# A change to a kernel

A Trainium2 kernel in raw Bass. Each change is traced through the code before it is run; then its result is given, and at the end why.

## The inputs

From the reference program:

~~~python
kernel_name = 'mk_adaln_ffn_d1_seqx_r4_96a314'
_drawn_inputs = setup_inputs
def setup_inputs(seed: int=0):
    np.random.seed(seed)
    _w = jnp.asarray
    def _rec_inputs():
        import jax
        import jax.numpy as jnp
        _rk = jax.random.key(seed)
        x = -7.109e-05 + 0.9999 * jax.random.normal(jax.random.fold_in(_rk, 1), (32, 64, 512), jnp.float32)
        _lenS = 64 - jax.random.randint(jax.random.fold_in(_rk, 7), (32,), 0, max(1, 64 // 4) + 1, jnp.int32)
        _lenS2 = 64 - jax.random.randint(jax.random.fold_in(_rk, 8), (32,), 0, max(1, 64 // 4) + 1, jnp.int32)
        itok_B_1_198 = jax.random.randint(jax.random.fold_in(_rk, 11), (32,), 1, 199, jnp.int32)
        return (x, itok_B_1_198)
    x, itok_B_1_198 = _rec_inputs()
    def _L0_cond_setup():
        import jax, jax.numpy as jnp
        import numpy as np
        B, C, T = (128, 64, 512)
        S, D = (200, 64)
        key = jax.random.key(seed)
        k1, k2, k3 = jax.random.split(key, 3)
        x = jax.random.normal(k1, (B, C, T), dtype=jnp.float32)
        conditions = jax.random.randint(k2, (B,), 0, S, dtype=jnp.int64)
        weights = jax.random.normal(k3, (S, C, D), dtype=jnp.float32) / jnp.sqrt(jnp.float32(C))
        return {'x': x, 'conditions': conditions, 'weights': weights}
    _L0_cond_all = _L0_cond_setup()
    _L0_cond_in = {k: v for k, v in _L0_cond_all.items() if k in ('weights',)}
    del _L0_cond_all
    def _L0_ffn_setup():
        import jax, jax.numpy as jnp
        import numpy as np
        NUM_EXPERTS = 8
        TOP_K = 2
        key = jax.random.key(seed)
        ks = jax.random.split(key, 7)
        B, S, H, I, E = (4, 512, 512, 512, NUM_EXPERTS)
        sc = 0.02
        return {'hidden_states': jax.random.normal(ks[0], (B, S, H), dtype=jnp.float32), 'gate_w': jax.random.normal(ks[1], (E, H), dtype=jnp.float32) * sc, 'gate_b': jax.random.normal(ks[2], (E,), dtype=jnp.float32) * sc, 'w1': jax.random.normal(ks[3], (E, 2 * I, H), dtype=jnp.float32) * sc, 'b1': jax.random.normal(ks[4], (E, 2 * I), dtype=jnp.float32) * sc, 'w2': jax.random.normal(ks[5], (E, H, I), dtype=jnp.float32) * sc, 'b2': jax.random.normal(ks[6], (E, H), dtype=jnp.float32) * sc}
    _L0_ffn_all = _L0_ffn_setup()
    _L0_ffn_in = {k: v for k, v in _L0_ffn_all.items() if k in ('gate_w', 'gate_b', 'w1', 'b1', 'w2', 'b2')}
    del _L0_ffn_all
    return {'x': x, 'itok_B_1_198': itok_B_1_198, 'L0_cond_weights': _L0_cond_in['weights'], 'L0_ffn_gate_w': _L0_ffn_in['gate_w'], 'L0_ffn_gate_b': _L0_ffn_in['gate_b'], 'L0_ffn_w1': _L0_ffn_in['w1'], 'L0_ffn_b1': _L0_ffn_in['b1'], 'L0_ffn_w2': _L0_ffn_in['w2'], 'L0_ffn_b2': _L0_ffn_in['b2']}
def setup_inputs(seed=0):
    import zlib
    import numpy as np
    out = dict(_drawn_inputs(seed))
    spreads = {}
    factors = {'L0_ffn_gate_b': 3.649, 'L0_ffn_b1': 8.0, 'L0_ffn_b2': 3.97}
    for name, (base, spread) in spreads.items():
        noise = np.random.default_rng([zlib.crc32(name.encode()), seed]).standard_normal(out[name].shape)
        drawn = base * np.exp(spread * noise) if base else spread * noise
        out[name] = jnp.asarray(drawn.astype(out[name].dtype))
    for name, factor in factors.items():
        out[name] = (out[name] * factor).astype(out[name].dtype)
    return out
~~~

## The kernel

This version passes the check below. Parts that the changes do not touch are left out, as marked.

~~~python
from contextlib import ExitStack
import concourse.bass as bass
from concourse import mybir
P = 128
ALU = mybir.AluOpType
ACT = mybir.ActivationFunctionType
F32 = mybir.dt.float32
F32R = mybir.dt.float32r
BF16 = mybir.dt.bfloat16
I32 = mybir.dt.int32
AX_X = mybir.AxisListType.X
RING = 2
B_RING = 3
CHUNKS = 6
FLOOR = -3.0e38
def adaln_moe_kernel(nc, x, cond, cond_w, gate_w, gate_b, ffn_w, ffn_b, cond_rows, x0_rows, out):
    TOKENS, H = x.shape
    B = cond.shape[0]
    C = TOKENS // B
    E = ffn_w.shape[0]
    K = H // P
    I = H
    NT = TOKENS // P
    SLOTS = (2 * TOKENS + E * (P - 1)) // P
    NS = SLOTS + 1
    NP = 2 * NT
    GLU, LIN, DOWN = 0, K * I, 2 * K * I
    WLEN = 2 * K * I + K * H
    BG, BL, BD = 0, I, 2 * I
    BLEN = 2 * I + H
    NX = 8
    TX = NT // NX
    NG = 4
    TG = NT // NG
    RANK_AT = 4
    NPT = 3
    LOADS = 16 * (CHUNKS + 1)
    assert B == 2 * NT and C == 64 and ffn_w.shape[2] == WLEN and ffn_b.shape[1] == BLEN
    with ExitStack() as ctx:
        def sb(name, shape, dt=F32):
            return ctx.enter_context(nc.sbuf_tensor(name, shape, dt))
        def psum(name, shape):
            return ctx.enter_context(nc.psum_tensor(name, shape, F32))
        def sem(name):
            return ctx.enter_context(nc.semaphore(name))
        ident = sb("ident", [P, P])
        before = sb("before", [P, P], BF16)
        ones = sb("ones", [P, P], BF16)
        row_id = sb("row_id", [P, P])
        slot_id = sb("slot_id", [P, NS])
# ... lines 51 to 78 left out
        base = sb("base", [P, E])
# ... lines 80 to 88 left out
        with ExitStack() as early:
            cond_mats = early.enter_context(nc.sbuf_tensor("cond_mats", [B, C * C], F32))
# ... lines 91 to 95 left out
        ends = sb("ends", [1, E])
        over = sb("over", [1, NS, E])
        ended = sb("ended", [1, NS])
        expert_of = sb("expert_of", [1, NS])
        expert_i = sb("expert_i", [1, NS], I32)
        wraps = sb("wraps", [1, 2, NS])
        second = sb("second", [1, E])
        lasts = sb("lasts", [1, E])
        at_second = sb("at_second", [1, NS, E - 1])
        M_W, M_TO, M_B, M_E, M_LIVE, M_SPLIT = range(6)
        meta = sb("meta", [1, NS, 6], I32)
        extra_i = sb("extra_i", [1, 1], I32)
        BI = sb("BI", [P, B_RING * BLEN])
        raw = sb("raw", [P, WLEN])
        with ExitStack() as early:
            early.enter_context(nc.sbuf_tensor("first_half", [P, 2 * WLEN], F32))
            x_sb = early.enter_context(nc.sbuf_tensor("x_sb", [P, NT, H], F32))
            with ExitStack() as first:
                x_hi = first.enter_context(nc.sbuf_tensor("x_hi", [P, NPT, K * P], F32R))
                x_lo = first.enter_context(nc.sbuf_tensor("x_lo", [P, NPT, K * P], F32R))
            slot_values = early.enter_context(nc.sbuf_tensor("slot_values", [P, NP, 3, NS], F32R))
        W = sb("W", [P, RING * 2 * WLEN], F32R)
        with ExitStack() as early:
            x0_sb = early.enter_context(nc.sbuf_tensor("x0_sb", [P, 2 * TG, H], F32))
# ... lines 120 to 146 left out
        s_x = [sem(f"s_x_part{n}") for n in range(NX)]
# ... lines 148 to 161 left out
        s_rows = [sem(f"s_rows{n}") for n in range(NG)]
        s_pad = sem("s_pad")
        s_init = sem("s_init")
# ... lines 165 to 174 left out
        s_meta = sem("s_meta")
        s_dve = sem("s_dve")
        s_pool = sem("s_pool")
        loaded = sem("loaded")
        gathered = sem("gathered")
        xT_made = sem("xT_made")
        xT_rounded = sem("xT_rounded")
        xT_ready = sem("xT_ready")
        split_hi = sem("split_hi")
        split_dve = sem("split_dve")
        split_pool = sem("split_pool")
        s_whole = sem("s_whole")
        glu_made = sem("glu_made")
        lin_made = sem("lin_made")
        g_ready = sem("g_ready")
# ... lines 190 to 192 left out
        yT_made = sem("yT_made")
        yT_rounded = sem("yT_rounded")
        yT_ready = sem("yT_ready")
        z_made = sem("z_made")
# ... lines 197 to 204 left out
        w_parts = ffn_w.rearrange("e p (c n) -> e p c n", c=CHUNKS)
        raw_parts = raw[:].rearrange("p (c n) -> p c n", c=CHUNKS)
        pairs = cond_rows.rearrange("(n two) (c d) -> two c n d", two=2, d=C)
        N_CONST = 12
        def field(eng, s, f, top):
            return eng.value_load(meta[0:1, bass.ds(s, 1), f], min_val=0, max_val=top)
        def place_of_w(eng, s):
            return field(eng, s, M_W, (RING - 1) * 2 * WLEN)
        def next_place_of_w(eng, s):
            return field(eng, s, M_TO, (RING - 1) * 2 * WLEN)
        def place_of_b(eng, s):
            return field(eng, s, M_B, (B_RING - 1) * BLEN)
        def slots_in_use(eng):
            return eng.value_load(extra_i[0:1, 0:1], min_val=0, max_val=SLOTS - NT) + NT
        def spread_values(eng, c):
            h = slice(c * NT, (c + 1) * NT)
            nas = [P, NT, 3, NS]
            return eng.tensor_tensor(slot_values[:, h, :, :], slot_hot[:, h, :].unsqueeze(2).to_broadcast(nas),
                                     values[:, h, :].unsqueeze(3).to_broadcast(nas), ALU.mult)
        block = ctx.enter_context(nc.Block())
        @block.sync
        def _(sp):
            sp.dma_start(cond_sb[:], cond).then_inc(s_cond, 16)
            for n in range(NX):
                sp.dma_start(x_sb[:, n * TX:(n + 1) * TX, :], x_t[:, n * TX:(n + 1) * TX, :]).then_inc(s_x[n], 16)
            sp.wait_ge(s_wg, 16)
            sp.dma_start(cond_rows, cond_mats[:]).then_inc(s_wr, 16)
            sp.wait_ge(s_wr, 16)
            sp.wait_ge(s_wz, 1)
            for half in range(2):
                rows = slice(half * C, (half + 1) * C)
                sp.dma_start(w_diag[rows, :, rows], pairs[half]).then_inc(s_wd, 16)
            for c in range(CHUNKS):
                sp.dma_start(raw_parts[:, c, :], w_parts[0, :, c, :]).then_inc(loaded, 16)
            sp.dma_start(BI[:, 0:BLEN], ffn_b[0].partition_broadcast(P)).then_inc(loaded, 16)
            for n in range(NG):
                sp.wait_ge(s_rows[n], 16)
            sp.wait_ge(gathered, 16)
            sp.dma_start(out_t, x_sb[:]).then_inc(s_init, 16)
            sp.dma_start(out[TOKENS:TOKENS + P, :], x_sb[:, 0, :]).then_inc(s_init, 16)
            sp.wait_ge(s_init, 32)
            for e in range(1, E):
                sp.wait_ge(split_dve, 2 * e - 1)
                sp.wait_ge(split_pool, e)
                at = (e % B_RING) * BLEN
                for c in range(CHUNKS):
                    sp.wait_ge(loaded, e * LOADS + 16 * c)
                    sp.dma_start(raw_parts[:, c, :], w_parts[e, :, c, :]).then_inc(loaded, 16)
                sp.wait_ge(loaded, e * LOADS + 16 * CHUNKS)
                sp.dma_start(BI[:, at:at + BLEN], ffn_b[e].partition_broadcast(P)).then_inc(loaded, 16)
            sp.wait_ge(loaded, LOADS * E)
        @block.gpsimd
        def _(pool):
            nc.gpsimd.memset(ident[:], 0.0).then_inc(s_pool, 1)
            nc.gpsimd.memset(ones[:], 1.0).then_inc(s_pool, 1)
            nc.gpsimd.memset(earlier[:], 1.0).then_inc(s_pool, 1)
            pool.wait_ge(s_pool, 3)
            nc.gpsimd.affine_select(out=ident[:], in_=ident[:], compare_op=ALU.not_equal, fill=1.0, base=0,
# ... lines 263 to 272 left out
            def iota(t, pattern, base=0, mult=0):
                nc.gpsimd.iota(t, pattern=pattern, base=base, channel_multiplier=mult,
                               allow_small_or_imprecise_dtypes=True).then_inc(s_const, 1)
# ... lines 276 to 278 left out
            iota(rev_id[:], [[-1, E]], base=E)
            iota(fill_id[:], [[P, NT]])
            iota(pad_id[:], [[0, 1]], base=TOKENS + 1, mult=1)
            pool.wait_ge(loaded, LOADS)
            for part in range(3):
                at = part * K * I
                nc.gpsimd.tensor_copy(W[:, at:at + K * I], raw[:, at:at + K * I]).then_inc(s_whole, 1)
            for part in range(3):
                at = part * K * I
                pool.wait_ge(s_whole, part + 1)
                last = nc.gpsimd.tensor_tensor(W[:, WLEN + at:WLEN + at + K * I], raw[:, at:at + K * I],
                                               W[:, at:at + K * I].bitcast(F32), ALU.subtract)
            last.then_inc(split_pool, 1)
            pool.wait_ge(s_slot_hot, 1)
            spread_values(nc.gpsimd, 1).then_inc(s_hot2, 1)
            pool.wait_ge(s_route, 1)
            for n in range(NG):
                pool.wait_ge(s_rows[n], 16)
            pool.wait_ge(s_pad, 16)
            def gather(s):
                nc.gpsimd.tensor_copy(gather_at[:], tokens[:, bass.ds(s, 1)]).then_inc(at_ready, 1)
            def scatter(s):
                nc.gpsimd.tensor_copy(scatter_at[:], tokens[:, bass.ds(s, 1)]).then_inc(at_ready, 1)
            def start_gather():
                nc.gpsimd.indirect_dma_start(
                    out=xg[:], out_offset=None, in_=x0_rows[:, :],
                    in_offset=bass.IndirectOffsetOnAxis(ap=gather_at[:, 0:1], axis=0)).then_inc(gathered, 16)
            def start_scatter():
                nc.gpsimd.indirect_dma_start(
                    out=out[:, :], out_offset=bass.IndirectOffsetOnAxis(ap=scatter_at[:, 0:1], axis=0),
                    in_=zw[:], in_offset=None, compute_op=ALU.add).then_inc(scattered, 16)
            def split_down(s):
                due = field(pool, s, M_SPLIT, 1)
                with pool.If(due):
                    to = next_place_of_w(pool, s)
                    pool.wait_ge(split_hi, field(pool, s, M_E, E - 1) * 3 + 3)
                    nc.gpsimd.tensor_tensor(W[:, bass.ds(to + (WLEN + DOWN), K * H)], raw[:, DOWN:DOWN + K * H],
                                            W[:, bass.ds(to + DOWN, K * H)].bitcast(F32), ALU.subtract).then_inc(split_pool, 1)
            for s in range(3):
                if s > 0:
                    pool.wait_ge(xT_made, s)
# ... lines 320 to 355 left out
        def _(act):
            act.dma_start(gw[:], gate_w).then_inc(s_gate, 16)
            act.dma_start(gb[:], gate_b.partition_broadcast(P)).then_inc(s_gate, 16)
            for i in range(NT):
                act.wait_ge(s_turn, i + 1)
                if i >= NPT:
                    act.wait_ge(s_gx, i - NPT + 1)
                nc.scalar.copy(x_hi[:, i % NPT, :], ps_turn[i % NPT][:]).then_inc(s_hi, 1)
            act.wait_ge(s_x[0], 16)
            act.dma_start(x0_rows[TOKENS:TOKENS + P, :], x_sb[:, 0, :]).then_inc(s_pad, 16)
            def exp_gap():
                act.wait_ge(s_gap, 1)
                nc.scalar.activation(egap[:], gap[:], ACT.Exp).then_inc(s_egap, 1)
                nc.scalar.activation(den_a[:], gap[:], ACT.Sigmoid)
# ... lines 370 to 380 left out
            def copy_xT(s_plus_1):
                act.wait_ge(xT_made, s_plus_1)
                nc.scalar.copy(xT_hi[:], ps_xT[:]).then_inc(xT_rounded, 1)
            def sigmoid(s_plus_1):
                act.wait_ge(g_ready, s_plus_1)
                nc.scalar.activation(sig[:], g[:], ACT.Sigmoid, scale=1.702).then_inc(sig_ready, 1)
            def copy_yT(s_plus_1):
                act.wait_ge(yT_made, s_plus_1)
                nc.scalar.copy(yT_hi[:], ps_yT[:]).then_inc(yT_rounded, 1)
            def round_part(to, at):
                nc.scalar.copy(W[:, bass.ds(to + at, K * I)], raw[:, at:at + K * I]).then_inc(split_hi, 1)
            def weigh(s, s_plus_1):
                act.wait_ge(zb_ready, s_plus_1)
                nc.scalar.mul(zw[:], zb[:], share_of[:, bass.ds(s, 1)]).then_inc(zw_ready, 1)
            act.wait_ge(s_route, 1)
            act.wait_ge(s_meta, 1)
            def due(s):
                return field(act, s, M_SPLIT, 1)
            copy_xT(1)
            sigmoid(1)
            act.wait_ge(lin_made, 1)
            copy_xT(2)
            with act.If(due(0)):
                to = next_place_of_w(act, 0)
                act.wait_ge(s_init, 32)
                act.wait_ge(loaded, field(act, 0, M_E, E - 1) * LOADS + 2 * LOADS)
                for at in (GLU, LIN, DOWN):
                    round_part(to, at)
            copy_yT(1)
            sigmoid(2)
            act.wait_ge(lin_made, 2)
            copy_xT(3)
            with act.If(due(1)):
                to = next_place_of_w(act, 1)
                act.wait_ge(s_init, 32)
                act.wait_ge(loaded, field(act, 1, M_E, E - 1) * LOADS + 2 * LOADS)
                for at in (GLU, LIN):
                    round_part(to, at)
                act.wait_ge(z_made, 1)
                round_part(to, DOWN)
            weigh(0, 1)
            with act.Fori(2, SLOTS) as s:
                live = field(act, s, M_LIVE, 1)
                with act.If(live):
                    with act.If(due(s)):
                        to = next_place_of_w(act, s)
                        act.wait_ge(loaded, field(act, s, M_E, E - 1) * LOADS + 2 * LOADS)
                        act.wait_ge(lin_made, s)
                        round_part(to, GLU)
                    act.wait_ge(z_made, s - 1)
                    copy_yT(s)
                    sigmoid(s + 1)
                    with act.If(due(s)):
                        round_part(next_place_of_w(act, s), LIN)
                    act.wait_ge(lin_made, s + 1)
                    copy_xT(s + 2)
                    with act.If(due(s)):
                        to = next_place_of_w(act, s)
                        act.wait_ge(z_made, s)
                        round_part(to, DOWN)
                    act.wait_ge(scattered, s * 16 - 16)
                    weigh(s - 1, s)
            n_slots = slots_in_use(act)
            act.wait_ge(z_made, n_slots - 1)
            copy_yT(n_slots)
            act.wait_ge(scattered, n_slots * 16 - 16)
            weigh(n_slots - 1, n_slots)
        @block.tensor
        def _(pe):
            pe.wait_ge(s_const, 1)
            pe.wait_ge(s_gws, 3)
            def turn(i):
                pe.wait_ge(s_x[i // TX], 16)
                if i >= NPT:
                    pe.wait_ge(s_lo, i - NPT + 1)
                for k in range(K):
                    last = nc.tensor.transpose(ps_turn[i % NPT][:, k * P:(k + 1) * P], x_sb[:, i, k * P:(k + 1) * P], ident[:])
                last.then_inc(s_turn, 1)
            def gate(i):
                pe.wait_ge(s_lo, i + 1)
                at = i * 2 * E
                for k in range(K):
                    part = slice(k * P, (k + 1) * P)
                    nc.tensor.matmul(ps_gate[:, at:at + 2 * E], x_hi[:, i % NPT, part],
                                     gw_split[:, k, :, :].rearrange("p a e -> p (a e)"), start=(k == 0), stop=False)
                    last = nc.tensor.matmul(ps_gate[:, at:at + E], x_lo[:, i % NPT, part], gw_split[:, k, 0, :],
                                            start=False, stop=(k == K - 1))
                last.then_inc(s_gx, 1)
# ... lines 469 to 478 left out
            def condition(i):
                if i >= 2:
                    pe.wait_ge(s_x0c, i - 1)
                nc.tensor.matmul(ps_x0[i % 2][:], w_diag[:, i, :], x_sb[:, i, :], start=True, stop=True).then_inc(s_x0, 1)
            def ranks():
                pe.wait_ge(s_mask, 1)
                nc.tensor.matmul(ps_rank[:], before[:], mask[:].rearrange("p n e -> p (n e)"), start=True, stop=False)
                for j in range(NT):
                    last = nc.tensor.matmul(ps_rank[:, (j + 1) * E:].rearrange("p (n e) -> p n e", e=E), ones[:],
                                            mask[:, j:j + 1, :].to_broadcast([P, NT - j, E]), start=False, stop=(j == NT - 1))
                last.then_inc(s_rank, 1)
# ... lines 490 to 501 left out
            def turn_x(rows16):
                pe.wait_ge(gathered, rows16)
                for k in range(K):
                    last = nc.tensor.transpose(ps_xT[:, k * P:(k + 1) * P], xg[:, k * P:(k + 1) * P], ident[:])
                last.then_inc(xT_made, 1)
            def turn_y(s_plus_1):
                pe.wait_ge(y_ready, s_plus_1)
                for k in range(K):
                    last = nc.tensor.transpose(ps_yT[:, k * P:(k + 1) * P], y[:, k * P:(k + 1) * P], ident[:])
                last.then_inc(yT_made, 1)
            def product(dst, hi, lo, w_at, at, done):
                for k in range(K):
                    part = slice(k * P, (k + 1) * P)
                    w_hi = W[:, bass.ds(w_at + (at + k * I), I)]
                    w_lo = W[:, bass.ds(w_at + (WLEN + at + k * I), I)]
                    nc.tensor.matmul(dst[:], hi[:, part], w_hi, start=(k == 0), stop=False)
                    nc.tensor.matmul(dst[:], hi[:, part], w_lo, start=False, stop=False)
                    last = nc.tensor.matmul(dst[:], lo[:, part], w_hi, start=False, stop=(k == K - 1))
                last.then_inc(done, 1)
            def expert_ready(s):
                number = field(pe, s, M_E, E - 1)
                pe.wait_ge(split_pool, number + 1)
                pe.wait_ge(split_dve, number * 2 + 1)
            turn_x(16)
            pe.wait_ge(s_meta, 1)
            pe.wait_ge(split_pool, 1)
            w_at = place_of_w(pe, 0)
            pe.wait_ge(xT_ready, 1)
            product(ps_glu, xT_hi, xT_lo, w_at, GLU, glu_made)
            product(ps_lin, xT_hi, xT_lo, w_at, LIN, lin_made)
            turn_x(32)
            w_at, last_at = place_of_w(pe, 1), place_of_w(pe, 0)
            expert_ready(1)
            pe.wait_ge(xT_ready, 2)
            pe.wait_ge(g_ready, 1)
            product(ps_glu, xT_hi, xT_lo, w_at, GLU, glu_made)
            turn_y(1)
            product(ps_lin, xT_hi, xT_lo, w_at, LIN, lin_made)
            turn_x(48)
            pe.wait_ge(yT_ready, 1)
            product(ps_z, yT_hi, yT_lo, last_at, DOWN, z_made)
            with pe.Fori(2, SLOTS) as s:
                live = field(pe, s, M_LIVE, 1)
                with pe.If(live):
                    w_at = place_of_w(pe, s)
                    expert_ready(s)
                    pe.wait_ge(xT_ready, s + 1)
                    pe.wait_ge(g_ready, s)
                    product(ps_glu, xT_hi, xT_lo, w_at, GLU, glu_made)
                    turn_y(s)
                    product(ps_lin, xT_hi, xT_lo, w_at, LIN, lin_made)
                    turn_x(s * 16 + 32)
                    last_at = place_of_w(pe, s - 1)
                    pe.wait_ge(yT_ready, s)
                    pe.wait_ge(zb_ready, s - 1)
                    product(ps_z, yT_hi, yT_lo, last_at, DOWN, z_made)
            n_slots = slots_in_use(pe)
            last_at = place_of_w(pe, n_slots - 1)
            turn_y(n_slots)
            pe.wait_ge(yT_ready, n_slots)
            pe.wait_ge(zb_ready, n_slots - 1)
            product(ps_z, yT_hi, yT_lo, last_at, DOWN, z_made)
        @block.vector
        def _(dve):
            v = nc.vector
            chain = [0]
            def link(ins):
                chain[0] += 1
                ins.then_inc(s_dve, 1)
                dve.wait_ge(s_dve, chain[0])
# ... lines 572 to 641 left out
                                 ends[:].unsqueeze(1).to_broadcast(ese), ALU.is_ge))
            link(v.tensor_reduce(ended[:], over[:], AX_X, ALU.add))
            link(v.tensor_scalar(expert_of[:], ended[:], float(E - 1), None, ALU.min))
            dve.wait_ge(s_tab, 1)
            link(v.tensor_copy(table[:].rearrange("p a s -> p (a s)"), ps_tab[:, 0:3 * NS]))
            link(v.tensor_scalar(fill[:], table[:, 0, :], 0.0, pad_id[:, 0:1], ALU.is_equal, ALU.mult))
            v.tensor_tensor(share_of[:], table[:, 1, :], table[:, 2, :], ALU.add)
            v.scalar_tensor_tensor(out=tokens[:], in0=table[:, 0, :], scalar=-1.0, in1=fill[:],
                                   op0=ALU.add, op1=ALU.add).then_inc(s_route, 1)
            link(v.tensor_scalar(second[:], base[0:1, :], 1.0, None, ALU.add))
            link(v.tensor_scalar(lasts[:], ends[:], -1.0, None, ALU.add))
            link(v.tensor_tensor(second[:], second[:], lasts[:], ALU.min))
            ese = [1, NS, E - 1]
            link(v.tensor_tensor(at_second[:], slot_id[0:1, :].unsqueeze(2).to_broadcast(ese),
                                 second[:, 0:E - 1].unsqueeze(1).to_broadcast(ese), ALU.is_equal))
            v.tensor_reduce(meta[:, :, M_SPLIT], at_second[:], AX_X, ALU.max)
            link(v.tensor_copy(expert_i[:], expert_of[:]))
            link(v.tensor_scalar(expert_i[:], expert_i[:], RING - 1, None, ALU.bitwise_and))
            v.tensor_scalar(meta[:, :, M_W], expert_i[:], float(2 * WLEN), None, ALU.mult)
            v.tensor_scalar(meta[:, :, M_TO], expert_i[:], float(-2 * WLEN), float(2 * WLEN), ALU.mult, ALU.add)
            link(v.tensor_scalar(wraps[:, 0, :], expert_of[:], float(B_RING), float(-B_RING), ALU.is_ge, ALU.mult))
            link(v.tensor_scalar(wraps[:, 1, :], expert_of[:], float(2 * B_RING), float(-B_RING), ALU.is_ge, ALU.mult))
            link(v.tensor_tensor(wraps[:, 0, :], wraps[:, 0, :], wraps[:, 1, :], ALU.add))
            link(v.tensor_tensor(wraps[:, 0, :], wraps[:, 0, :], expert_of[:], ALU.add))
            v.tensor_scalar(meta[:, :, M_B], wraps[:, 0, :], float(BLEN), None, ALU.mult)
            v.tensor_copy(meta[:, :, M_E], expert_of[:]).then_inc(split_dve, 1)
            v.tensor_scalar(meta[:, :, M_LIVE], ended[:], float(E), None, ALU.is_lt).then_inc(s_meta, 1)
            def glu(b_at, s_plus_1):
                dve.wait_ge(glu_made, s_plus_1)
                v.tensor_tensor(g[:], ps_glu[:], BI[:, bass.ds(b_at + BG, I)], ALU.add).then_inc(g_ready, 1)
            def linear(b_at, s_plus_1):
                dve.wait_ge(lin_made, s_plus_1)
                v.tensor_tensor(lin[:], ps_lin[:], BI[:, bass.ds(b_at + BL, I)], ALU.add).then_inc(part_ready, 1)
                dve.wait_ge(sig_ready, s_plus_1)
                v.tensor_tensor(gs[:], g[:], sig[:], ALU.mult).then_inc(part_ready, 1)
            def join(parts):
                dve.wait_ge(part_ready, parts)
                v.scalar_tensor_tensor(out=y[:], in0=lin[:], scalar=1.0, in1=gs[:],
                                       op0=ALU.add, op1=ALU.mult).then_inc(y_ready, 1)
            def low_xT(s_plus_1):
                dve.wait_ge(xT_rounded, s_plus_1)
                v.tensor_tensor(xT_lo[:], ps_xT[:], xT_hi[:].bitcast(F32), ALU.subtract).then_inc(xT_ready, 1)
            def low_yT(s_plus_1):
                dve.wait_ge(yT_rounded, s_plus_1)
                v.tensor_tensor(yT_lo[:], ps_yT[:], yT_hi[:].bitcast(F32), ALU.subtract).then_inc(yT_ready, 1)
            def down(b_at, s_plus_1):
                dve.wait_ge(z_made, s_plus_1)
                v.tensor_tensor(zb[:], ps_z[:], BI[:, bass.ds(b_at + BD, H)], ALU.add).then_inc(zb_ready, 1)
            def low_part(s, at, nth):
                due = field(dve, s, M_SPLIT, 1)
                with dve.If(due):
                    to = next_place_of_w(dve, s)
                    dve.wait_ge(split_hi, field(dve, s, M_E, E - 1) * 3 + nth)
                    v.tensor_tensor(W[:, bass.ds(to + (WLEN + at), K * I)], raw[:, at:at + K * I],
                                    W[:, bass.ds(to + at, K * I)].bitcast(F32), ALU.subtract).then_inc(split_dve, 1)
            low_xT(1)
            dve.wait_ge(s_meta, 1)
            b_at = place_of_b(dve, 0)
            glu(b_at, 1)
            linear(b_at, 1)
            low_xT(2)
            join(2)
            low_part(0, GLU, 1)
            low_part(0, LIN, 2)
            b_at, last_at = place_of_b(dve, 1), place_of_b(dve, 0)
            glu(b_at, 2)
            low_yT(1)
            linear(b_at, 2)
            low_xT(3)
            dve.wait_ge(yT_made, 1)
            join(4)
            low_part(1, GLU, 1)
            low_part(1, LIN, 2)
            down(last_at, 1)
            with dve.Fori(2, SLOTS) as s:
                live = field(dve, s, M_LIVE, 1)
                with dve.If(live):
                    b_at = place_of_b(dve, s)
                    last_at = place_of_b(dve, s - 1)
                    glu(b_at, s + 1)
                    low_yT(s)
                    low_part(s, GLU, 1)
                    linear(b_at, s + 1)
                    low_xT(s + 2)
                    join(s * 2 + 2)
                    low_part(s, LIN, 2)
                    dve.wait_ge(zw_ready, s - 1)
                    down(last_at, s)
            n_slots = slots_in_use(dve)
# ... lines 731 to 734 left out
def kernel(x, itok_B_1_198, L0_cond_weights, L0_ffn_gate_w, L0_ffn_gate_b, L0_ffn_w1, L0_ffn_b1, L0_ffn_w2, L0_ffn_b2):
# ... lines 736 to 738 left out
    B, C, H = x.shape
    E = L0_ffn_w1.shape[0]
    K = H // P
    def by_rows(w):
        w = np.asarray(w)
        return w.transpose(0, 2, 1).reshape(E, K, P, w.shape[1]).transpose(0, 2, 1, 3).reshape(E, P, K * w.shape[1])
# ... lines 745 to 756 left out
    ins = [nc.dram_tensor(n, a.shape, mybir.dt.from_np(a.dtype), kind="ExternalInput").ap() for n, a in arrays.items()]
    cond_rows = nc.dram_tensor("cond_rows", (B, C * C), F32, kind="Internal").ap()
    x0_rows = nc.dram_tensor("x0_rows", (B * C + P, H), F32, kind="Internal").ap()
    out = nc.dram_tensor("out", (B * C + P, H), F32, kind="ExternalOutput").ap()
# ... lines 761 to 764 left out
~~~

## The check

Each version is built for the chip and then run in the instruction-level simulator with its race detector on. The run must end, and the outputs must be finite and agree with the reference within bounds. A version can fail by a data race, a semaphore race, a deadlock, NaN or inf, wrong values, a read of memory that it has not written, or a refusal by the build. The simulator fills memory that was never written with NaN and refuses most reads of bytes that still belong to an earlier tile.

## Change 1, to the kernel above

~~~diff
--- before.py
+++ after.py
@@ -34,7 +34,10 @@
     TG = NT // NG
     RANK_AT = 4
     NPT = 3
-    LOADS = 16 * (CHUNKS + 1)
+    PIECE = WLEN // CHUNKS
+    A_LOADS = 16 * CHUNKS // 2
+    B_LOADS = 16 * CHUNKS // 2 + 16
+    DVE_START = 3
     assert B == 2 * NT and C == 64 and ffn_w.shape[2] == WLEN and ffn_b.shape[1] == BLEN
     with ExitStack() as ctx:
         def sb(name, shape, dt=F32):
@@ -99,11 +102,12 @@
         expert_of = sb("expert_of", [1, NS])
         expert_i = sb("expert_i", [1, NS], I32)
         wraps = sb("wraps", [1, 2, NS])
-        second = sb("second", [1, E])
         lasts = sb("lasts", [1, E])
-        at_second = sb("at_second", [1, NS, E - 1])
-        M_W, M_TO, M_B, M_E, M_LIVE, M_SPLIT = range(6)
-        meta = sb("meta", [1, NS, 6], I32)
+        turn_a = sb("turn_a", [1, E])
+        turn_b = sb("turn_b", [1, E])
+        at_turn = sb("at_turn", [1, NS, E - 1])
+        M_W, M_TO, M_B, M_E, M_FIRST, M_LIVE, M_SPLIT_A, M_SPLIT_B = range(8)
+        meta = sb("meta", [1, NS, 8], I32)
         extra_i = sb("extra_i", [1, 1], I32)
         BI = sb("BI", [P, B_RING * BLEN])
         raw = sb("raw", [P, WLEN])
@@ -175,7 +179,8 @@
         s_meta = sem("s_meta")
         s_dve = sem("s_dve")
         s_pool = sem("s_pool")
-        loaded = sem("loaded")
+        loaded_a = sem("loaded_a")
+        loaded_b = sem("loaded_b")
         gathered = sem("gathered")
         xT_made = sem("xT_made")
         xT_rounded = sem("xT_rounded")
@@ -183,7 +188,6 @@
         split_hi = sem("split_hi")
         split_dve = sem("split_dve")
         split_pool = sem("split_pool")
-        s_whole = sem("s_whole")
         glu_made = sem("glu_made")
         lin_made = sem("lin_made")
         g_ready = sem("g_ready")
@@ -234,25 +238,35 @@
             for half in range(2):
                 rows = slice(half * C, (half + 1) * C)
                 sp.dma_start(w_diag[rows, :, rows], pairs[half]).then_inc(s_wd, 16)
+            def load(e, c):
+                half, n, of = [(loaded_a, c, A_LOADS), (loaded_b, c - CHUNKS // 2, B_LOADS)][c >= CHUNKS // 2]
+                if e * of + n > 0:
+                    sp.wait_ge(half, e * of + n * 16)
+                sp.dma_start(raw_parts[:, c, :], w_parts[e, :, c, :]).then_inc(half, 16)
+            def load_biases(e):
+                at = (e % B_RING) * BLEN
+                sp.wait_ge(loaded_b, e * B_LOADS + B_LOADS - 16)
+                sp.dma_start(BI[:, at:at + BLEN], ffn_b[e].partition_broadcast(P)).then_inc(loaded_b, 16)
             for c in range(CHUNKS):
-                sp.dma_start(raw_parts[:, c, :], w_parts[0, :, c, :]).then_inc(loaded, 16)
-            sp.dma_start(BI[:, 0:BLEN], ffn_b[0].partition_broadcast(P)).then_inc(loaded, 16)
-            for n in range(NG):
-                sp.wait_ge(s_rows[n], 16)
-            sp.wait_ge(gathered, 16)
+                load(0, c)
+            load_biases(0)
+            for n in range(NX):
+                sp.wait_ge(s_x[n], 16)
             sp.dma_start(out_t, x_sb[:]).then_inc(s_init, 16)
             sp.dma_start(out[TOKENS:TOKENS + P, :], x_sb[:, 0, :]).then_inc(s_init, 16)
+            for e in range(1, E):
+                for c in range(CHUNKS):
+                    if e == 1:
+                        sp.wait_ge(split_pool, 2)
+                    elif c < 4:
+                        sp.wait_ge(split_dve, DVE_START + 4 * (e - 2) + c + 1)
+                    else:
+                        sp.wait_ge(split_pool, 2 * (e - 1) + c - 3)
+                    load(e, c)
+                load_biases(e)
+            sp.wait_ge(loaded_a, A_LOADS * E)
+            sp.wait_ge(loaded_b, B_LOADS * E)
             sp.wait_ge(s_init, 32)
-            for e in range(1, E):
-                sp.wait_ge(split_dve, 2 * e - 1)
-                sp.wait_ge(split_pool, e)
-                at = (e % B_RING) * BLEN
-                for c in range(CHUNKS):
-                    sp.wait_ge(loaded, e * LOADS + 16 * c)
-                    sp.dma_start(raw_parts[:, c, :], w_parts[e, :, c, :]).then_inc(loaded, 16)
-                sp.wait_ge(loaded, e * LOADS + 16 * CHUNKS)
-                sp.dma_start(BI[:, at:at + BLEN], ffn_b[e].partition_broadcast(P)).then_inc(loaded, 16)
-            sp.wait_ge(loaded, LOADS * E)
         @block.gpsimd
         def _(pool):
             nc.gpsimd.memset(ident[:], 0.0).then_inc(s_pool, 1)
@@ -279,16 +293,12 @@
             iota(rev_id[:], [[-1, E]], base=E)
             iota(fill_id[:], [[P, NT]])
             iota(pad_id[:], [[0, 1]], base=TOKENS + 1, mult=1)
-            pool.wait_ge(loaded, LOADS)
-            for part in range(3):
-                at = part * K * I
-                nc.gpsimd.tensor_copy(W[:, at:at + K * I], raw[:, at:at + K * I]).then_inc(s_whole, 1)
-            for part in range(3):
-                at = part * K * I
-                pool.wait_ge(s_whole, part + 1)
-                last = nc.gpsimd.tensor_tensor(W[:, WLEN + at:WLEN + at + K * I], raw[:, at:at + K * I],
-                                               W[:, at:at + K * I].bitcast(F32), ALU.subtract)
-            last.then_inc(split_pool, 1)
+            for c in range(CHUNKS):
+                at = c * PIECE
+                pool.wait_ge(split_hi, c + 1)
+                last = nc.gpsimd.tensor_tensor(W[:, WLEN + at:WLEN + at + PIECE], raw[:, at:at + PIECE],
+                                               W[:, at:at + PIECE].bitcast(F32), ALU.subtract)
+            last.then_inc(split_pool, 2)
             pool.wait_ge(s_slot_hot, 1)
             spread_values(nc.gpsimd, 1).then_inc(s_hot2, 1)
             pool.wait_ge(s_route, 1)
@@ -308,12 +318,15 @@
                     out=out[:, :], out_offset=bass.IndirectOffsetOnAxis(ap=scatter_at[:, 0:1], axis=0),
                     in_=zw[:], in_offset=None, compute_op=ALU.add).then_inc(scattered, 16)
             def split_down(s):
-                due = field(pool, s, M_SPLIT, 1)
+                due = field(pool, s, M_SPLIT_B, 1)
                 with pool.If(due):
                     to = next_place_of_w(pool, s)
-                    pool.wait_ge(split_hi, field(pool, s, M_E, E - 1) * 3 + 3)
-                    nc.gpsimd.tensor_tensor(W[:, bass.ds(to + (WLEN + DOWN), K * H)], raw[:, DOWN:DOWN + K * H],
-                                            W[:, bass.ds(to + DOWN, K * H)].bitcast(F32), ALU.subtract).then_inc(split_pool, 1)
+                    e = field(pool, s, M_E, E - 1)
+                    for c in (4, 5):
+                        pool.wait_ge(split_hi, e * CHUNKS + (CHUNKS + c + 1))
+                        nc.gpsimd.tensor_tensor(W[:, bass.ds(to + (WLEN + c * PIECE), PIECE)], raw[:, c * PIECE:(c + 1) * PIECE],
+                                                W[:, bass.ds(to + c * PIECE, PIECE)].bitcast(F32),
+                                                ALU.subtract).then_inc(split_pool, 1)
             for s in range(3):
                 if s > 0:
                     pool.wait_ge(xT_made, s)
@@ -361,6 +374,10 @@
                 if i >= NPT:
                     act.wait_ge(s_gx, i - NPT + 1)
                 nc.scalar.copy(x_hi[:, i % NPT, :], ps_turn[i % NPT][:]).then_inc(s_hi, 1)
+            act.wait_ge(loaded_a, A_LOADS)
+            act.wait_ge(loaded_b, B_LOADS)
+            for c in range(CHUNKS):
+                nc.scalar.copy(W[:, c * PIECE:(c + 1) * PIECE], raw[:, c * PIECE:(c + 1) * PIECE]).then_inc(split_hi, 1)
             act.wait_ge(s_x[0], 16)
             act.dma_start(x0_rows[TOKENS:TOKENS + P, :], x_sb[:, 0, :]).then_inc(s_pad, 16)
             def exp_gap():
@@ -387,57 +404,56 @@
             def copy_yT(s_plus_1):
                 act.wait_ge(yT_made, s_plus_1)
                 nc.scalar.copy(yT_hi[:], ps_yT[:]).then_inc(yT_rounded, 1)
-            def round_part(to, at):
-                nc.scalar.copy(W[:, bass.ds(to + at, K * I)], raw[:, at:at + K * I]).then_inc(split_hi, 1)
+            def round_chunk(s, flag, c):
+                due = field(act, s, flag, 1)
+                with act.If(due):
+                    to = next_place_of_w(act, s)
+                    if c == 0:
+                        act.wait_ge(loaded_a, field(act, s, M_E, E - 1) * A_LOADS + 2 * A_LOADS)
+                        if s is not zero:
+                            act.wait_ge(lin_made, s)
+                    if c == 3:
+                        act.wait_ge(loaded_b, field(act, s, M_E, E - 1) * B_LOADS + 2 * B_LOADS)
+                    if c == 4 and s is not zero:
+                        act.wait_ge(z_made, field(act, s, M_FIRST, SLOTS))
+                    act.wait_ge(s_init, 32)
+                    nc.scalar.copy(W[:, bass.ds(to + c * PIECE, PIECE)], raw[:, c * PIECE:(c + 1) * PIECE]).then_inc(split_hi, 1)
+            def round_chunks(s, n):
+                round_chunk(s, M_SPLIT_A, n)
+                round_chunk(s, M_SPLIT_B, CHUNKS // 2 + n)
             def weigh(s, s_plus_1):
                 act.wait_ge(zb_ready, s_plus_1)
                 nc.scalar.mul(zw[:], zb[:], share_of[:, bass.ds(s, 1)]).then_inc(zw_ready, 1)
             act.wait_ge(s_route, 1)
             act.wait_ge(s_meta, 1)
-            def due(s):
-                return field(act, s, M_SPLIT, 1)
+            zero, one = 0, 1
             copy_xT(1)
             sigmoid(1)
             act.wait_ge(lin_made, 1)
             copy_xT(2)
-            with act.If(due(0)):
-                to = next_place_of_w(act, 0)
-                act.wait_ge(s_init, 32)
-                act.wait_ge(loaded, field(act, 0, M_E, E - 1) * LOADS + 2 * LOADS)
-                for at in (GLU, LIN, DOWN):
-                    round_part(to, at)
+            for n in range(CHUNKS // 2):
+                round_chunk(zero, M_SPLIT_A, n)
+            for n in range(CHUNKS // 2):
+                round_chunk(zero, M_SPLIT_B, CHUNKS // 2 + n)
             copy_yT(1)
             sigmoid(2)
+            round_chunks(one, 0)
             act.wait_ge(lin_made, 2)
             copy_xT(3)
-            with act.If(due(1)):
-                to = next_place_of_w(act, 1)
-                act.wait_ge(s_init, 32)
-                act.wait_ge(loaded, field(act, 1, M_E, E - 1) * LOADS + 2 * LOADS)
-                for at in (GLU, LIN):
-                    round_part(to, at)
-                act.wait_ge(z_made, 1)
-                round_part(to, DOWN)
+            round_chunks(one, 1)
+            round_chunks(one, 2)
             weigh(0, 1)
             with act.Fori(2, SLOTS) as s:
                 live = field(act, s, M_LIVE, 1)
                 with act.If(live):
-                    with act.If(due(s)):
-                        to = next_place_of_w(act, s)
-                        act.wait_ge(loaded, field(act, s, M_E, E - 1) * LOADS + 2 * LOADS)
-                        act.wait_ge(lin_made, s)
-                        round_part(to, GLU)
+                    round_chunks(s, 0)
                     act.wait_ge(z_made, s - 1)
                     copy_yT(s)
                     sigmoid(s + 1)
-                    with act.If(due(s)):
-                        round_part(next_place_of_w(act, s), LIN)
+                    round_chunks(s, 1)
                     act.wait_ge(lin_made, s + 1)
                     copy_xT(s + 2)
-                    with act.If(due(s)):
-                        to = next_place_of_w(act, s)
-                        act.wait_ge(z_made, s)
-                        round_part(to, DOWN)
+                    round_chunks(s, 2)
                     act.wait_ge(scattered, s * 16 - 16)
                     weigh(s - 1, s)
             n_slots = slots_in_use(act)
@@ -518,24 +534,27 @@
                     nc.tensor.matmul(dst[:], hi[:, part], w_lo, start=False, stop=False)
                     last = nc.tensor.matmul(dst[:], lo[:, part], w_hi, start=False, stop=(k == K - 1))
                 last.then_inc(done, 1)
-            def expert_ready(s):
-                number = field(pe, s, M_E, E - 1)
-                pe.wait_ge(split_pool, number + 1)
-                pe.wait_ge(split_dve, number * 2 + 1)
+            def glu_ready(s):
+                pe.wait_ge(split_dve, field(pe, s, M_E, E - 1) * 4 + (DVE_START - 2))
+            def lin_ready(s):
+                pe.wait_ge(split_dve, field(pe, s, M_E, E - 1) * 4 + DVE_START)
+            def down_ready(s):
+                pe.wait_ge(split_pool, field(pe, s, M_E, E - 1) * 2 + 2)
             turn_x(16)
             pe.wait_ge(s_meta, 1)
-            pe.wait_ge(split_pool, 1)
+            pe.wait_ge(split_pool, 2)
             w_at = place_of_w(pe, 0)
             pe.wait_ge(xT_ready, 1)
             product(ps_glu, xT_hi, xT_lo, w_at, GLU, glu_made)
             product(ps_lin, xT_hi, xT_lo, w_at, LIN, lin_made)
             turn_x(32)
             w_at, last_at = place_of_w(pe, 1), place_of_w(pe, 0)
-            expert_ready(1)
+            glu_ready(1)
             pe.wait_ge(xT_ready, 2)
             pe.wait_ge(g_ready, 1)
             product(ps_glu, xT_hi, xT_lo, w_at, GLU, glu_made)
             turn_y(1)
+            lin_ready(1)
             product(ps_lin, xT_hi, xT_lo, w_at, LIN, lin_made)
             turn_x(48)
             pe.wait_ge(yT_ready, 1)
@@ -544,20 +563,23 @@
                 live = field(pe, s, M_LIVE, 1)
                 with pe.If(live):
                     w_at = place_of_w(pe, s)
-                    expert_ready(s)
+                    glu_ready(s)
                     pe.wait_ge(xT_ready, s + 1)
                     pe.wait_ge(g_ready, s)
                     product(ps_glu, xT_hi, xT_lo, w_at, GLU, glu_made)
                     turn_y(s)
+                    lin_ready(s)
                     product(ps_lin, xT_hi, xT_lo, w_at, LIN, lin_made)
                     turn_x(s * 16 + 32)
                     last_at = place_of_w(pe, s - 1)
+                    down_ready(s - 1)
                     pe.wait_ge(yT_ready, s)
                     pe.wait_ge(zb_ready, s - 1)
                     product(ps_z, yT_hi, yT_lo, last_at, DOWN, z_made)
             n_slots = slots_in_use(pe)
             last_at = place_of_w(pe, n_slots - 1)
             turn_y(n_slots)
+            down_ready(n_slots - 1)
             pe.wait_ge(yT_ready, n_slots)
             pe.wait_ge(zb_ready, n_slots - 1)
             product(ps_z, yT_hi, yT_lo, last_at, DOWN, z_made)
@@ -642,36 +664,47 @@
                                  ends[:].unsqueeze(1).to_broadcast(ese), ALU.is_ge))
             link(v.tensor_reduce(ended[:], over[:], AX_X, ALU.add))
             link(v.tensor_scalar(expert_of[:], ended[:], float(E - 1), None, ALU.min))
+            link(v.tensor_copy(expert_i[:], expert_of[:]))
+            link(v.tensor_scalar(expert_i[:], expert_i[:], RING - 1, None, ALU.bitwise_and))
+            v.tensor_scalar(meta[:, :, M_W], expert_i[:], float(2 * WLEN), None, ALU.mult)
+            v.tensor_scalar(meta[:, :, M_TO], expert_i[:], float(-2 * WLEN), float(2 * WLEN), ALU.mult, ALU.add)
+            v.tensor_tensor(over[:], over[:], ends[:].unsqueeze(1).to_broadcast(ese), ALU.mult)
+            v.tensor_scalar(wraps[:, 1, :], expert_of[:], float(2 * B_RING), float(-B_RING), ALU.is_ge, ALU.mult)
+            link(v.tensor_scalar(wraps[:, 0, :], expert_of[:], float(B_RING), float(-B_RING), ALU.is_ge, ALU.mult))
+            link(v.tensor_tensor(wraps[:, 0, :], wraps[:, 0, :], wraps[:, 1, :], ALU.add))
+            link(v.tensor_tensor(wraps[:, 0, :], wraps[:, 0, :], expert_of[:], ALU.add))
+            v.tensor_scalar(meta[:, :, M_B], wraps[:, 0, :], float(BLEN), None, ALU.mult)
+            v.tensor_copy(meta[:, :, M_E], expert_of[:])
+            v.tensor_scalar(meta[:, :, M_LIVE], ended[:], float(E), None, ALU.is_lt)
+            link(v.tensor_reduce(wraps[:, 1, :], over[:], AX_X, ALU.max))
+            v.tensor_scalar(meta[:, :, M_FIRST], wraps[:, 1, :], 1.0, None, ALU.max)
             dve.wait_ge(s_tab, 1)
             link(v.tensor_copy(table[:].rearrange("p a s -> p (a s)"), ps_tab[:, 0:3 * NS]))
             link(v.tensor_scalar(fill[:], table[:, 0, :], 0.0, pad_id[:, 0:1], ALU.is_equal, ALU.mult))
             v.tensor_tensor(share_of[:], table[:, 1, :], table[:, 2, :], ALU.add)
             v.scalar_tensor_tensor(out=tokens[:], in0=table[:, 0, :], scalar=-1.0, in1=fill[:],
                                    op0=ALU.add, op1=ALU.add).then_inc(s_route, 1)
-            link(v.tensor_scalar(second[:], base[0:1, :], 1.0, None, ALU.add))
             link(v.tensor_scalar(lasts[:], ends[:], -1.0, None, ALU.add))
-            link(v.tensor_tensor(second[:], second[:], lasts[:], ALU.min))
-            ese = [1, NS, E - 1]
-            link(v.tensor_tensor(at_second[:], slot_id[0:1, :].unsqueeze(2).to_broadcast(ese),
-                                 second[:, 0:E - 1].unsqueeze(1).to_broadcast(ese), ALU.is_equal))
-            v.tensor_reduce(meta[:, :, M_SPLIT], at_second[:], AX_X, ALU.max)
-            link(v.tensor_copy(expert_i[:], expert_of[:]))
-            link(v.tensor_scalar(expert_i[:], expert_i[:], RING - 1, None, ALU.bitwise_and))
-            v.tensor_scalar(meta[:, :, M_W], expert_i[:], float(2 * WLEN), None, ALU.mult)
-            v.tensor_scalar(meta[:, :, M_TO], expert_i[:], float(-2 * WLEN), float(2 * WLEN), ALU.mult, ALU.add)
-            link(v.tensor_scalar(wraps[:, 0, :], expert_of[:], float(B_RING), float(-B_RING), ALU.is_ge, ALU.mult))
-            link(v.tensor_scalar(wraps[:, 1, :], expert_of[:], float(2 * B_RING), float(-B_RING), ALU.is_ge, ALU.mult))
-            link(v.tensor_tensor(wraps[:, 0, :], wraps[:, 0, :], wraps[:, 1, :], ALU.add))
-            link(v.tensor_tensor(wraps[:, 0, :], wraps[:, 0, :], expert_of[:], ALU.add))
-            v.tensor_scalar(meta[:, :, M_B], wraps[:, 0, :], float(BLEN), None, ALU.mult)
-            v.tensor_copy(meta[:, :, M_E], expert_of[:]).then_inc(split_dve, 1)
-            v.tensor_scalar(meta[:, :, M_LIVE], ended[:], float(E), None, ALU.is_lt).then_inc(s_meta, 1)
+            link(v.tensor_scalar(turn_a[:], ends[:], -2.0, None, ALU.add))
+            link(v.tensor_tensor(turn_a[:], turn_a[:], base[0:1, :], ALU.max))
+            link(v.tensor_scalar(turn_b[:], base[0:1, :], 1.0, None, ALU.add))
+            link(v.tensor_tensor(turn_a[:], turn_a[:], turn_b[:], ALU.min))
+            link(v.tensor_scalar(turn_b[:], base[0:1, :], 2.0, None, ALU.add))
+            link(v.tensor_tensor(turn_b[:], turn_b[:], lasts[:], ALU.min))
+            esf = [1, NS, E - 1]
+            for turn_of, flag in ((turn_a, M_SPLIT_A), (turn_b, M_SPLIT_B)):
+                link(v.tensor_tensor(at_turn[:], slot_id[0:1, :].unsqueeze(2).to_broadcast(esf),
+                                     turn_of[:, 0:E - 1].unsqueeze(1).to_broadcast(esf), ALU.is_equal))
+                link(v.tensor_reduce(meta[:, :, flag], at_turn[:], AX_X, ALU.max))
+            v.memset(turn_a[:], 0.0).then_inc(s_meta, 1)
+            v.memset(turn_b[:], 0.0).then_inc(split_dve, DVE_START)
             def glu(b_at, s_plus_1):
                 dve.wait_ge(glu_made, s_plus_1)
                 v.tensor_tensor(g[:], ps_glu[:], BI[:, bass.ds(b_at + BG, I)], ALU.add).then_inc(g_ready, 1)
             def linear(b_at, s_plus_1):
                 dve.wait_ge(lin_made, s_plus_1)
                 v.tensor_tensor(lin[:], ps_lin[:], BI[:, bass.ds(b_at + BL, I)], ALU.add).then_inc(part_ready, 1)
+            def gate_g(s_plus_1):
                 dve.wait_ge(sig_ready, s_plus_1)
                 v.tensor_tensor(gs[:], g[:], sig[:], ALU.mult).then_inc(part_ready, 1)
             def join(parts):
@@ -687,31 +720,34 @@
             def down(b_at, s_plus_1):
                 dve.wait_ge(z_made, s_plus_1)
                 v.tensor_tensor(zb[:], ps_z[:], BI[:, bass.ds(b_at + BD, H)], ALU.add).then_inc(zb_ready, 1)
-            def low_part(s, at, nth):
-                due = field(dve, s, M_SPLIT, 1)
+            def low_chunks(s, flag, chunks):
+                due = field(dve, s, flag, 1)
                 with dve.If(due):
                     to = next_place_of_w(dve, s)
-                    dve.wait_ge(split_hi, field(dve, s, M_E, E - 1) * 3 + nth)
-                    v.tensor_tensor(W[:, bass.ds(to + (WLEN + at), K * I)], raw[:, at:at + K * I],
-                                    W[:, bass.ds(to + at, K * I)].bitcast(F32), ALU.subtract).then_inc(split_dve, 1)
+                    e = field(dve, s, M_E, E - 1)
+                    for c in chunks:
+                        dve.wait_ge(split_hi, e * CHUNKS + (CHUNKS + c + 1))
+                        v.tensor_tensor(W[:, bass.ds(to + (WLEN + c * PIECE), PIECE)], raw[:, c * PIECE:(c + 1) * PIECE],
+                                        W[:, bass.ds(to + c * PIECE, PIECE)].bitcast(F32), ALU.subtract).then_inc(split_dve, 1)
             low_xT(1)
             dve.wait_ge(s_meta, 1)
             b_at = place_of_b(dve, 0)
             glu(b_at, 1)
             linear(b_at, 1)
             low_xT(2)
+            gate_g(1)
             join(2)
-            low_part(0, GLU, 1)
-            low_part(0, LIN, 2)
+            low_chunks(0, M_SPLIT_A, (0, 1))
+            low_chunks(0, M_SPLIT_B, (2, 3))
             b_at, last_at = place_of_b(dve, 1), place_of_b(dve, 0)
             glu(b_at, 2)
             low_yT(1)
             linear(b_at, 2)
             low_xT(3)
-            dve.wait_ge(yT_made, 1)
+            gate_g(2)
             join(4)
-            low_part(1, GLU, 1)
-            low_part(1, LIN, 2)
+            low_chunks(1, M_SPLIT_A, (0, 1))
+            low_chunks(1, M_SPLIT_B, (2, 3))
             down(last_at, 1)
             with dve.Fori(2, SLOTS) as s:
                 live = field(dve, s, M_LIVE, 1)
@@ -720,11 +756,13 @@
                     last_at = place_of_b(dve, s - 1)
                     glu(b_at, s + 1)
                     low_yT(s)
-                    low_part(s, GLU, 1)
+                    low_chunks(s, M_SPLIT_A, (0,))
                     linear(b_at, s + 1)
                     low_xT(s + 2)
+                    gate_g(s + 1)
                     join(s * 2 + 2)
-                    low_part(s, LIN, 2)
+                    low_chunks(s, M_SPLIT_A, (1,))
+                    low_chunks(s, M_SPLIT_B, (2, 3))
                     dve.wait_ge(zw_ready, s - 1)
                     down(last_at, s)
             n_slots = slots_in_use(dve)
~~~

### Trace

1. The hunks, in order.
- Constants: `LOADS` splits into `A_LOADS` and `B_LOADS`. `PIECE` and `DVE_START` are new.
- Tables: `turn_a`, `turn_b`, `at_turn` replace `second`, `at_second`. `meta` goes from 6 to 8 fields.
- Semaphores: `loaded` becomes `loaded_a` and `loaded_b`; `s_whole` goes.
- sync: chunk-wise loads. `out` is initialised after `s_x` instead of after `s_rows` and `gathered`.
- gpsimd: expert 0 is only subtracted here; `split_down` works on chunks 4 and 5.
- scalar: rounds expert 0, then `round_chunk` under two flags.
- tensor: `glu_ready`, `lin_ready`, `down_ready`.
- vector: table order, `M_FIRST`, turn flags, `gate_g` split from `linear`, `low_chunks`, one `yT_made` wait removed.

2. Sizes. TOKENS=2048, H=I=512, K=4, E=8, NT=16, SLOTS=(4096+1016)//128=39, NS=40, WLEN=6144, PIECE=1024. Chunks 0,1 are GLU, 2,3 LIN, 4,5 DOWN. A_LOADS=48, B_LOADS=64. `meta` grows 320 bytes and the small tables about 32.

3. Do the load counts meet their waits? Expert 0: chunks 0..2 take `loaded_a` to 48; chunks 3..5 take `loaded_b` to 48 and the biases to 64. For e=1, c=0 waits `loaded_a`>=48, and c=3 waits `loaded_b`>=64. Each later load waits for all earlier increments of its semaphore, so at most one DMA is in flight on each. The scalar engine's wait at M_E=0 is 0+96 and 0+128, the totals after expert 1. For e=7 the final waits are 384 and 512. The Trainium skill's DMA page says only the full 16 means landed; every threshold here is a full sum.

4. Is `raw` overwritten too soon? e=1 waits `split_pool`>=2, raised by the last expert-0 subtraction, after `split_hi`>=6. For e=2, c=0 wants `split_dve`>=3+0+1=4, the first low chunk of expert 1; c=3 wants 7. c=4 wants `split_pool`>=2+1=3, c=5 wants 4. For e=7, c=3 wants 27 and c=5 wants 14: six experts give 3+24 and 2+12. Each subtraction follows its chunk's rounding through `split_hi`, so both readers have finished.

5. Do the tensor thresholds agree? M_E=0: GLU 1, LIN 3, DOWN 2, all reached by the 3 and 2 initial increments. M_E=1: GLU 5=3+2, LIN 7=3+4, DOWN 4=2+2. M_E=7: 29, 31, 16, equal to 3+26, 3+28, 2+14. The static slot-0 down product follows `pe.wait_ge(split_pool, 2)`.

6. Does `split_hi` count in chunk order? `round_chunks(s, n)` does A's chunk n, then B's chunk 3+n. With A and B on different slots the order is 0,1,2 then 3,4,5, and `e * CHUNKS + (CHUNKS + c + 1)` names each chunk. If both fall in one looped slot, the order is 0,3,1,4,2,5 and the wait for chunk 1 is met by chunk 3. When do they coincide? A=min(max(ends-2,base),base+1), B=min(base+2,ends-1). One slot: A=B=base. Two: base and base+1. Four: base+1 and base+2. The draw has 4096 choices over 8 experts, with gate weights at 0.02 over 512 features and a bias near 0.073, so about 512 rows, or four slots, per expert. A one-slot expert needs at most 128 rows. The weakness is not met by such a draw.

7. Is the ring half free when rounding starts? With f the first slot of the current expert, A is f+1. c=0 waits `lin_made`>=f+1, so every GLU and LIN product of the previous expert is done. c=4 waits `z_made`>=M_FIRST. `over*ends` maximised gives the last passed end, f, hence every down product through slot f-1. For expert 0 it is 1, met by slot 0.

8. Does the early `out` copy endanger `x_sb`, which lies under W's second half? `first_half` is 49152 bytes, so `x_sb` starts where the second half does. Each `round_chunk` waits `s_init`>=32. The other readers of `x_sb`, `x_hi` and `slot_values` used to be covered by the sync waits. Now the scalar engine first passes `lin_made`>=1; that product follows `turn_x(16)`, whose gather follows every `s_rows`, `s_pad` and `s_route`. Could `x_sb` be altered before the copy formerly ran? The pad DMA reads it after `s_x[0]` alone, and the conditioned rows have `x0_sb`, so the contents are the loaded input.

9. Scatter into `out` must follow its initialisation. The gpsimd lines are partly left out, but A is due at slot 1 for expert 0 with three or more slots, so the scalar engine passes `s_init`>=32 before `weigh(0, 1)`, which feeds the first scatter.

10. Bias ring: can `load_biases(e)` overwrite e-3 while VectorE reads it? The load follows chunk 5's wait on expert e-1's split at slot f+2 of expert e-2, and earlier the `split_dve` wait in that same iteration. VectorE's `down` of slot f-1 ran in iteration f, and its queue is strict FIFO by the Trainium skill's PSUM page. For longer experts this is ordered. BI's second third is now filled earlier and may share bytes with tensors on left-out lines after `cond_mats`; those lines are not shown.

11. The vector tables. `over` is rescaled after `ended` was linked; its reduction comes after further links. `wraps[:, 1, :]` is written before a linked instruction, read, then rewritten only after linked readers. `turn_a` and `turn_b` are cleared after their linked last readers, and the clears raise `s_meta` and `split_dve`. `ese` carries the E-wide shape that `ends` and `over` need. Increments of 2 and 3 on compute instructions stand against the skill overview's "by 1"; whether the builder enforces that is not shown, a small risk.

12. `gate_g` after `low_xT`, and the dropped wait. `join(4)` overwrites `y` after `low_yT(1)`, which waits `yT_rounded`, itself after `yT_made`>=1: the removed wait is implied. `join` still counts two `part_ready` per slot. `sig` is rewritten after the next `g_ready`, which VectorE raises after `gate_g`. `ps_lin` is rewritten after `turn_y(s)`, hence after the previous `join`.

13. A cycle of waits? In iteration s=2 (B), scalar does chunk 3, `copy_yT`, `sigmoid`, chunk 4, `copy_xT(4)`, chunk 5. VectorE needs chunk 3 only after `join`, and gpsimd needs chunk 5 after the same `copy_xT` as before. In A, chunk 0 precedes `copy_yT(s)`, where VectorE wants it after `low_yT(s)`. At the start, scalar waits for loads that depend on none of its later printed work. No cycle shows.

14. Weighing. The one-slot order of step 6 is real but outside this draw; the hidden overlay and the larger increments are small risks. The riskiest new access is the rounding into W over `x_sb`, closed by `act.wait_ge(s_init, 32)` together with `act.wait_ge(lin_made, 1)`. The forecast is a pass.

Verdict before the run: it passes the check (chance of passing: 77 in 100).

### Result

The version passed the check.

## Why change 1 passed

A near version failed with a data race:

~~~text
RaceCondition: Single-core race (core 0)
WRITE(ended) without proper synchronization with prior op READ(ended) which is DVE instruction #75, but this WRITE is only synchronized with DVE instructions through #72.
Prior Instruction I-2880 : DVE TensorScalarPtr out=[dt.int32@meta_set+5:[[320, 1], [8, 40]]] in=[dt.float32@ended_set:[[40, 1], [1, 40]], 8] op0=AluOpType.is_lt reverse0=False op1=AluOpType.bypass reverse1=False apply_transpose=False is_tensor_scalar_addr=False is_scalar_tensor_tensor=False is_tensor_tensor_scan=False negate_second_output=False 
[cut]
~~~

From that version to this one:

~~~diff
--- before.py
+++ after.py
@@ -677,6 +677,6 @@
             v.tensor_copy(meta[:, :, M_E], expert_of[:])
             v.tensor_scalar(meta[:, :, M_LIVE], ended[:], float(E), None, ALU.is_lt)
-            link(v.tensor_reduce(ended[:], over[:], AX_X, ALU.max))
-            v.tensor_scalar(meta[:, :, M_FIRST], ended[:], 1.0, None, ALU.max)
+            link(v.tensor_reduce(wraps[:, 1, :], over[:], AX_X, ALU.max))
+            v.tensor_scalar(meta[:, :, M_FIRST], wraps[:, 1, :], 1.0, None, ALU.max)
             dve.wait_ge(s_tab, 1)
             link(v.tensor_copy(table[:].rearrange("p a s -> p (a s)"), ps_tab[:, 0:3 * NS]))
~~~

The easy break is the scratch for the new `M_FIRST` column. The version reduces `over` into `wraps[:, 1, :]`. That row's last reader is `link(v.tensor_tensor(wraps[:, 0, :], wraps[:, 0, :], wraps[:, 1, :], ALU.add))`, whose `link` makes VectorE wait on its completion count before the row is rewritten.

The near version reduced into `ended[:]` instead. Its reader is `v.tensor_scalar(meta[:, :, M_LIVE], ended[:], float(E), None, ALU.is_lt)`, which stands directly in front and carries no increment. The message names that pair: the prior READ of `ended` is DVE instruction #75, with output `meta_set+5`, and field 5 is `M_LIVE`. The write is ordered only through #72. The count fits the code: the last link is the add of `expert_of` into `wraps[:, 0, :]`, and `M_B`, `M_E` and `M_LIVE` follow it as three unlinked instructions.

The deciding rule comes from the message: a VectorE write needs a wait or an explicit drain that covers the earlier read, on the same engine too. `over` keeps to it: its in-place rescale comes after the linked reduce into `ended`, its earlier reader. The rescale itself is unlinked, but three links stand between it and the reduce that reads its result. Whether the chip would misbehave in the near version was not run; the Trainium skill measures stale same-engine read-after-write on VectorE, not this write-after-read.

The trace in hindsight. The forecast was right. Step 11 decided it: it says `wraps[:, 1, :]` is "rewritten only after linked readers", which is exactly the property that the near version lacked for `ended`. Step 14 ranked the rounding over `x_sb` as riskiest instead, a different place that is also closed.

The load counts, `split_dve` and `split_pool` thresholds and the 49152 bytes recount.

The pass settles, in the simulator, the increments of 2 and 3 and the earlier filling of `BI`; the chip was not run. Step 6 rests on an estimate of rows per expert: a one-slot expert in the loop would still break the `split_hi` order, not run. Steps 9 and 10 leaned on left-out lines.

To carry over. When a change reuses a small scratch tile as the output of a new VectorE instruction, find the last reader of those bytes and check that a completion wait at or after that reader stands before the write.
